# A change to a kernel

A Trainium2 kernel in Tile for eight cores. Each change is traced through the code before it is run; then its result is given, and at the end why.

## The inputs

From the reference program:

~~~python
kernel_name = 'mk_conv_seq_d2_conv_nchw256_cc1be4'
~~~

The reference program's inputs, by name, type and shape, before any split over the cores:

~~~text
x: bfloat16 [32, 256, 32, 32]
L0_conv_Wg: bfloat16 [128, 256]
L0_conv_bg: bfloat16 [128]
L0_conv_Wth: bfloat16 [128, 256]
L0_conv_bth: bfloat16 [128]
L0_conv_Wph: bfloat16 [128, 256]
L0_conv_bph: bfloat16 [128]
L0_conv_Ww: bfloat16 [256, 128]
L0_conv_bw: bfloat16 [256]
L0_conv_gamma: bfloat16 [256]
L0_conv_beta: bfloat16 [256]
L1_conv_weights: bfloat16 [256, 256, 3, 3]
L1_conv_gamma: bfloat16 [256]
L1_conv_beta: bfloat16 [256]
~~~

## The kernel

This version passes the check below.

~~~python
import math
import ml_dtypes
import numpy as np
from concourse import bass, mybir
from concourse.libnrt import (
    PhysicalAddress,
    get_dma_mask_from_physical,
    logical_to_physical_core_id,
)
BF16 = mybir.dt.bfloat16
F16 = mybir.dt.float16
F32 = mybir.dt.float32
AF = mybir.ActivationFunctionType
ALU = mybir.AluOpType
ET = mybir.EngineType
AX = mybir.AxisListType
GROUPS = [list(range(8))]
J = 4
HW = 1024
PW = 34
EPS = 1e-5
G = 4
NPIX = 32 * HW
O_X = 0
O_U = 16384
O_YP = 28672
O_ZZ = 36864
O_REC = 53248
O_P = 36864
O_TH = 69632
O_PH = 73728
O_G = 77824
O_YN = 84064
O_SGN = 90112
O_HS = 99328
O_UP = 108544
O_RAW = 117760
O_A = 127232
O_WY = 136576
O_V = 153664
O_YC = 153664
O_ZERO = 157760
def input_shard_spec():
    return {"x": (("core_a", "core_b", "hbm"), None, None, None)}
def kernel(tc, ins, outs):
    nc = tc.nc
    out = outs[0]
    x_in = ins["x"]
    eye = np.eye(128, dtype=np.float32)
    identb_d = nc.inline_tensor(eye.astype(ml_dtypes.bfloat16), name="c_identb")
    with (
        tc.sbuf_pool(name="misc", bufs=1) as misc,
        tc.sbuf_pool(name="main", bufs=1) as main,
    ):
        xall = main.tile([128, J, 2, HW], BF16, name="x", offset=O_X)
        xt = [xall[:, j] for j in range(J)]
        wsm = misc.tile([128, 3, 256], BF16, name="wsm")
        ww = misc.tile([128, 2, 128], BF16, name="ww")
        identb = misc.tile([128, 128], BF16, name="identb")
        identh = misc.tile([128, 128], F16, name="identh")
        vecb = misc.tile([128, 16], BF16, name="vecb")
        vec = misc.tile([128, 16], F32, name="vec")
        raw = [main.tile([128, 2304], BF16, name=f"raw{h}", offset=O_RAW + h * 4608) for h in range(2)]
        def xview(j):
            return x_in[j].rearrange("(k p) h w -> p k (h w)", p=128)
        nc.gpsimd.dma_start(out=identb[:], in_=identb_d[:, :])
        nc.sync.dma_start(out=wsm[:, 1, :], in_=ins["L0_conv_Wph"][:, :])
        nc.scalar.dma_start(out=wsm[:, 0, :], in_=ins["L0_conv_Wth"][:, :])
        nc.sync.dma_start(out=xt[0][:, 0, :], in_=xview(0)[:, 0, :])
        nc.scalar.dma_start(out=xt[0][:, 1, :], in_=xview(0)[:, 1, :])
        nc.sync.dma_start(out=wsm[:, 2, :], in_=ins["L0_conv_Wg"][:, :])
        with nc.allow_non_contiguous_dma("small vectors"):
            nc.gpsimd.dma_start(out=vecb[:, 0:1], in_=ins["L0_conv_bth"].rearrange("(p o) -> p o", o=1))
        nc.scalar.dma_start(out=ww[:], in_=ins["L0_conv_Ww"].rearrange("(k p) c -> p k c", p=128))
        nc.sync.dma_start(out=xt[1], in_=xview(1))
        wv = ins["L1_conv_weights"].rearrange("(k p) i a b -> k p (i a b)", p=128)
        for h in range(2):
            nc.sync.dma_start(out=raw[h][:], in_=wv[h])
        nc.sync.dma_start(out=xt[2], in_=xview(2))
        nc.sync.dma_start(out=xt[3], in_=xview(3))
        with nc.allow_non_contiguous_dma("small vectors"):
            for c, n in ((4, "L0_conv_gamma"), (6, "L0_conv_beta")):
                nc.sync.dma_start(out=vecb[:, c : c + 2], in_=ins[n].rearrange("(k p) -> p k", p=128))
            for c, n in ((8, "L1_conv_gamma"), (12, "L1_conv_beta")):
                for half in range(2):
                    nc.sync.dma_start(
                        out=vecb[half * 64 : half * 64 + 64, c : c + 4], in_=ins[n].rearrange("(g p) -> p g", p=64)
                    )
        nc.vector.tensor_copy(identh[:], identb[:])
        mhalf = misc.tile([128, 2], F32, name="mhalf")
        nc.gpsimd.memset(mhalf[:], -0.5)
        st1 = misc.tile([128, 2, 9, 6], F32, name="st1")
        mv1 = misc.tile([128, 2, 2, 2], F32, name="mv1")
        sq1 = misc.tile([128, 2, 2], F32, name="sq1")
        rcv1 = misc.tile([128, 8, 8], F32, name="rcv1")
        gl1 = misc.tile([128, 2, 2], F32, name="gl1")
        s1 = misc.tile([128, 2], F32, name="s1")
        t1 = misc.tile([128, 2], F32, name="t1")
        tmp1 = misc.tile([128, 2], F32, name="tmp1")
        nm1 = misc.tile([128, 2], F32, name="nm1")
        asum = misc.tile([128, 2], F32, name="asum")
        asp = misc.tile([128, 2, 2], F32, name="asp")
        asg = misc.tile([128, 4], F32, name="asg")
        en = misc.tile([128, 4], F32, name="en")
        acc2 = misc.tile([128, G, 2, 15], F32, name="acc2")
        acc = acc2[:, :, 0]
        nc.gpsimd.memset(acc2[:], 0.0)
        rsall = misc.tile([128, J, 8, 1], F32, name="rsall")
        inr = misc.tile([128, J * 8], F32, name="inr")
        inrb = misc.tile([128, J * 8], BF16, name="inrb")
        ones = misc.tile([128, 1], BF16, name="ones")
        flag = misc.tile([1, 1], F32, name="flag")
        nc.gpsimd.memset(ones[:], 1.0)
        diag = misc.tile([128, 2, 128], F16, name="diag")
        W1 = misc.tile([128, 3, 2, 64], BF16, name="W1")
        wT = misc.tile([128, 6, 128], BF16, name="wT")
        wwT = misc.tile([128, 2, 128], BF16, name="wwT")
        wyall = main.tile([128, J, 2, HW], F16, name="wy", offset=O_WY)
        wy = [wyall[:, j] for j in range(J)]
        U = main.tile([128, 12, 2, 256], BF16, name="U", offset=O_U)
        sgn = [main.tile([128, 9, 256], BF16, name=f"sgn{h}", offset=O_SGN + h * 4608) for h in range(2)]
        up = [main.tile([128, 2, 3, 256], BF16, name=f"up{h}", offset=O_UP + h * 3072) for h in range(2)]
        e02 = main.tile([128, 2, 3, 256], BF16, name="e02", offset=O_UP + 6144)
        def sign_weights(h, part):
            isl = slice(part * 128, part * 128 + 128)
            nc.scalar.activation(
                sgn[h][:, :, isl].rearrange("p t i -> p i t"),
                raw[h][:].rearrange("p (i t) -> p i t", t=9)[:, isl], AF.Sign,
            )
        def abs_weights(h, part):
            nc.vector.tensor_reduce(
                asp[:, h, part : part + 1], raw[h][:, part * 1152 : part * 1152 + 1152], AX.X, ALU.add,
                apply_absolute_value=True,
            )
            if part == 1:
                nc.vector.tensor_tensor(asum[:, h : h + 1], asp[:, h, 0:1], asp[:, h, 1:2], ALU.add)
        def prep_weights(h):
            nc.gpsimd.tensor_tensor(e02[:, h], sgn[h][:, 0:3], sgn[h][:, 6:9], ALU.add)
            nc.gpsimd.tensor_tensor(up[h][:, 0], e02[:, h], sgn[h][:, 3:6], ALU.add)
            nc.gpsimd.tensor_tensor(up[h][:, 1], e02[:, h], sgn[h][:, 3:6], ALU.subtract)
        def utrans(h, parts):
            for kk in parts:
                src = up[h][:, kk - 1] if kk in (1, 2) else sgn[h][:, kk * 2 : kk * 2 + 3, :]
                nc.sync.dma_start_transpose(
                    out=U[:, kk * 3 : kk * 3 + 3].rearrange("p e k o -> p (e k) o")[:, :, h * 128 : h * 128 + 128],
                    in_=src.rearrange("p e i -> p (e i)"),
                )
        def w1trans():
            nc.sync.dma_start_transpose(
                out=W1[:].rearrange("p e k o -> p (e k) o"),
                in_=sgn[0][0:64, 3:6, :].rearrange("p e i -> p (e i)"),
            )
        with tc.psum_pool(name="psA", bufs=1) as psA:
            def mm(dtype=F32, n=512):
                return psA.tile([128, n], dtype, name="mm", tag="mm", bufs=4)
            zero = main.tile([128, 512], BF16, name="zero", offset=O_ZERO)
            nc.vector.memset(zero[:], 0.0)
            def warm(n):
                ps = mm()
                for _ in range(n):
                    nc.tensor.matmul(ps[:], zero[:, :128], zero[:], start=True, stop=True)
            th, ph, gT, P, yn = {}, {}, {}, {}, {}
            def wtrans(i):
                pw = mm(BF16, 1024)
                for k in range(2):
                    nc.tensor.transpose(pw[:, k * 128 : (k + 1) * 128], wsm[:, i, k * 128 : (k + 1) * 128], identb[:])
                nc.vector.tensor_copy(wT[:, i * 2 : i * 2 + 2, :].rearrange("p a b -> p (a b)"), pw[:, :256])
            def wwtrans():
                pw = mm(BF16, 1024)
                for k in range(2):
                    nc.tensor.transpose(pw[:, k * 128 : (k + 1) * 128], ww[:, k, :], identb[:])
                nc.vector.tensor_copy(wwT[:].rearrange("p a b -> p (a b)"), pw[:, :256])
            pending = []
            def later(evacuate, wait=True):
                if wait:
                    pending.append(evacuate)
                else:
                    evacuate()
            def project(j, wi, n):
                d = ph if wi else th
                if n == 0:
                    o = (O_PH if wi else O_TH) + j % 2 * 2048
                    d[j] = main.tile([128, HW], F16, name=f"{'ph' if wi else 'th'}{j}", offset=o)
                ps = mm()
                for k in range(2):
                    nc.tensor.matmul(
                        ps[:], wT[:, wi * 2 + k, :], xt[j][:, k, n * 512 : (n + 1) * 512],
                        start=(k == 0), stop=(k == 1),
                    )
                dsl = d[j][:, n * 512 : (n + 1) * 512]
                if wi == 0 and j != 1 and j + n != 1:
                    later(lambda: nc.scalar.activation(dsl, ps[:], AF.Identity, bias=vec[:, 0:1]), j > 1)
                elif wi == 0:
                    nc.vector.tensor_scalar_add(dsl, ps[:], vec[:, 0:1])
                else:
                    nc.vector.tensor_copy(dsl, ps[:])
            def project_first():
                for wi, d in ((1, ph), (0, th)):
                    d[0] = main.tile([128, HW], F16, name=f"{'ph' if wi else 'th'}0", offset=O_PH if wi else O_TH)
                ps = [mm(), mm(), mm()]
                for k in range(2):
                    for p, (wi, n) in zip(ps, ((1, 0), (0, 0), (0, 1))):
                        nc.tensor.matmul(
                            p[:], wT[:, wi * 2 + k, :], xt[0][:, k, n * 512 : (n + 1) * 512],
                            start=(k == 0), stop=(k == 1),
                        )
                nc.vector.tensor_copy(ph[0][:, :512], ps[0][:])
                nc.scalar.activation(th[0][:, :512], ps[1][:], AF.Identity, bias=vec[:, 0:1])
                nc.vector.tensor_scalar_add(th[0][:, 512:], ps[2][:], vec[:, 0:1])
            def project_g(j, q):
                if q == 0:
                    gT[j] = main.tile([128, 8, 129], F16, name=f"g{j}", offset=O_G + j % 3 * 2080)
                    nc.gpsimd.memset(gT[j][:, :, 128:129], 1.0)
                ps = mm()
                for t in range(4):
                    m = q * 4 + t
                    for k in range(2):
                        nc.tensor.matmul(
                            ps[:, t * 128 : (t + 1) * 128], xt[j][:, k, m * 128 : (m + 1) * 128], wT[:, 4 + k, :],
                            start=(k == 0), stop=(k == 1),
                        )
                nc.vector.tensor_copy(
                    gT[j][:, q * 4 : q * 4 + 4, :128], ps[:].rearrange("p (t c) -> p t c", c=128)
                )
            def qkv(j):
                return [
                    lambda: project(j, 1, 0), lambda: project(j, 0, 0), lambda: project(j, 0, 1),
                    lambda: project(j, 1, 1), lambda: project_g(j, 0), lambda: project_g(j, 1),
                ]
            def ftile(j, m):
                if m == 0:
                    P[j] = main.tile([128, 8, HW], F16, name=f"P{j}", offset=O_P + (j % 2) * 16384)
                ps = psA.tile([128, HW], F32, name="f", tag="f", bufs=2)
                for n in range(2):
                    nc.tensor.matmul(
                        ps[:, n * 512 : (n + 1) * 512], ph[j][:, m * 128 : (m + 1) * 128],
                        th[j][:, n * 512 : (n + 1) * 512], start=True, stop=True,
                    )
                nc.scalar.activation(P[j][:, m, :], ps[:], AF.Exp)
            ypsum = {}
            def ytile(j, t):
                if t == 0:
                    yn[j] = main.tile([128, 8, 128], F16, name=f"yn{j}", offset=O_YN + (j % 2) * 2048)
                if t % 2 == 0 or (j == J - 1 and t == 7):
                    ypsum[j] = mm()
                ps = ypsum[j]
                o = (t % 2) * 129
                for m in range(8):
                    nc.tensor.matmul(
                        ps[:, o : o + 129], P[j][:, m, t * 128 : (t + 1) * 128], gT[j][:, m, :],
                        start=(m == 0), stop=(m == 7),
                    )
                last = j == J - 1 and t >= 6
                if t % 2 == 1 or last:
                    a = 0 if t % 2 == 0 or not last else 1
                    b = t % 2 + 1
                    v = ps[:, :258].rearrange("p (t c) -> p t c", c=129)[:, a:b]
                    tsl = slice(t - t % 2 + a, t + 1)
                    rs = rsall[:, j, tsl, :]
                    nc.vector.reciprocal(rs, v[:, :, 128:129])
                    nc.vector.tensor_tensor(
                        yn[j][:, tsl, :], v[:, :, :128], rs.broadcast_to([128, b - a, 128]), ALU.mult
                    )
            yc = {}
            def ytrans(j, n, tiles=range(4), eng="v"):
                a, b = tiles[0] * 128, tiles[-1] * 128 + 128
                if tiles[0] == 0:
                    yc[j, n] = main.tile([128, 512], F16, name=f"yc{j}{n}", offset=O_YC + (j * 2 + n) % 4 * 1024)
                if eng == "d":
                    nc.sync.dma_start_transpose(
                        out=yc[j, n][:].rearrange("p (t q) -> p t q", t=4),
                        in_=yn[j][:, n * 4 : n * 4 + 4, :].rearrange("p t c -> p (t c)"),
                    )
                    return
                pt = mm(F16, 1024)
                for t in tiles:
                    nc.tensor.transpose(pt[:, t * 128 : (t + 1) * 128], yn[j][:, n * 4 + t, :], identh[:])
                if eng == "v":
                    nc.vector.tensor_copy(yc[j, n][:, a:b], pt[:, a:b])
                else:
                    nc.scalar.copy(yc[j, n][:, a:b], pt[:, a:b])
            def wyout(j, n):
                for h in range(2):
                    ps = mm()
                    nc.tensor.matmul(ps[:], wwT[:, h, :], yc[j, n][:], start=True, stop=True)
                    nc.vector.bn_stats(st1[:, h, j * 2 + n, :], ps[:])
                    later(lambda h=h, ps=ps: nc.scalar.copy(wy[j][:, h, n * 512 : (n + 1) * 512], ps[:]))
            def fbank(dtype=F32, n=HW):
                return psA.tile([128, n], dtype, name="f", tag="f", bufs=2)
            def wyout_late(j, n, a, b):
                w = b - a
                if w == 512:
                    part = [fbank()[:, :w] for _ in range(2)]
                elif w > 256:
                    part = [mm()[:, :w] for _ in range(2)]
                else:
                    ps = mm()
                    part = [ps[:, h * w : h * w + w] for h in range(2)]
                for h in range(2):
                    nc.tensor.matmul(part[h], wwT[:, h, :], yc[j, n][:, a:b], start=True, stop=True)
                slot = 7 if a else 5 + n * (j * 2 + n == 7)
                def stats(h):
                    if (j, n) == (J - 1, 0):
                        junk = misc.tile([128, 512], F16, name="sq", tag="sq", bufs=1)
                        nc.scalar.activation(
                            wy[j][:, h, :512], part[h], AF.Copy, accum_out=sq1[:, h, 0:1])
                        nc.scalar.activation(junk[:], part[h], AF.Square, accum_out=sq1[:, h, 1:2])
                        if h == 1:
                            nc.gpsimd.tensor_scalar_mul(mv1[:, 1], sq1[:], 1.0 / 3584.0)
                        return
                    nc.vector.bn_stats(st1[:, h, slot, :], part[h])
                    if w > 256:
                        nc.scalar.copy(wy[j][:, h, n * 512 + a : n * 512 + b], part[h])
                    elif h == 1:
                        nc.scalar.copy(
                            wy[j][:, :, n * 512 + a : n * 512 + b], ps[:, : 2 * w].rearrange("p (h c) -> p h c", h=2))
                return lambda: stats(0), lambda: stats(1)
            def in_range():
                r = rsall[:].rearrange("p a b c -> p (a b c)")
                nc.gpsimd.tensor_scalar(inr[:], r, 1.0 / 60000.0, 1.0 / 64.0, ALU.max, ALU.min)
                nc.gpsimd.tensor_tensor(inr[:], inr[:], r, ALU.subtract)
                nc.gpsimd.tensor_tensor(inrb[:], inr[:], inr[:], ALU.mult)
            def count_flag(ps):
                nc.tensor.matmul(ps[0:1, : J * 8], ones[:], inrb[:], start=True, stop=True)
            def set_flag(ps):
                nc.vector.tensor_scalar(
                    inr[0:1, :], ps[0:1, : J * 8], 0.0, 0.0, ALU.not_equal, ALU.add, accum_out=flag[:])
            def shift1(k):
                nc.vector.scalar_tensor_tensor(
                    t1[:, k : k + 1], nm1[:, k : k + 1], s1[:, k : k + 1], vec[:, 6 + k : 7 + k], ALU.mult, ALU.add
                )
            def local_stats():
                for h in range(2):
                    nc.vector.bn_aggr(mv1[:, 0, h, :], st1[:, h, 0:8, :].rearrange("p a b -> p (a b)"))
                nc.vector.tensor_tensor(tmp1[:], mv1[:, 0, :, 0], mv1[:, 0, :, 0], ALU.mult)
                nc.vector.tensor_tensor(mv1[:, 0, :, 1], tmp1[:], mv1[:, 0, :, 1], ALU.add)
            def safe_rest():
                for h in range(2):
                    nc.vector.bn_aggr(sq1[:, h, :], st1[:, h, 8, :])
                nc.vector.tensor_tensor(tmp1[:], sq1[:, :, 0], sq1[:, :, 0], ALU.mult)
                nc.vector.tensor_tensor(sq1[:, :, 1], tmp1[:], sq1[:, :, 1], ALU.add)
                nc.vector.tensor_scalar_mul(mv1[:, 1], sq1[:], 1.0 / 7.0)
            def unsafe():
                return nc.values_load(flag[:].bitcast(mybir.dt.int32), min_val=0, max_val=0x7F800000) != 0
            def safe_attention(scratch, scores):
                o = 158784
                thf = main.tile([128, HW], F32, name="thf", offset=o)
                phf = main.tile([128, HW], F32, name="phf", offset=o + 4096)
                Ps = main.tile([128, HW], F16, name="Ps", offset=o + 8192)
                PT = main.tile([128, 8, 128], F16, name="PT", offset=o + 10240)
                gs = main.tile([128, 8, 128], F16, name="gs", offset=o + 12288)
                ys = main.tile([128, HW], F16, name="ys", offset=o + 14336)
                ycs = main.tile([128, 512], F16, name="ycs", offset=o + 16384)
                xs = main.tile([128, 2, HW], BF16, name="xs", offset=o + 17408)
                tht = main.tile([128, 128], F32, name="tht", offset=o + 21504)
                mx = misc.tile([128, 3], F32, name="mx")
                p0, p1 = scratch[0][:], scratch[1][:]
                p0h = p0.bitcast(F16)
                ps2 = scores[:]
                xf = xall[:].rearrange("p j k n -> p (j k n)")
                wyf = wyall[:].rearrange("p j k n -> p (j k n)")
                stf = st1[:].rearrange("p h a b -> p h (a b)")
                with tc.For_i(0, J) as j:
                    nc.vector.tensor_copy(xs[:].rearrange("p k n -> p (k n)"), xf[:, bass.ds(j * 2048, 2048)])
                    for wi, d in ((0, thf), (1, phf)):
                        for n in range(2):
                            for k in range(2):
                                nc.tensor.matmul(
                                    p0, wT[:, wi * 2 + k, :], xs[:, k, n * 512 : (n + 1) * 512],
                                    start=(k == 0), stop=(k == 1),
                                )
                            nsl = slice(n * 512, (n + 1) * 512)
                            if wi == 0:
                                nc.vector.tensor_scalar_add(d[:, nsl], p0, vec[:, 0:1])
                            else:
                                nc.vector.tensor_copy(d[:, nsl], p0)
                    for m in range(8):
                        for k in range(2):
                            nc.tensor.matmul(
                                p1[:, m % 4 * 128 : m % 4 * 128 + 128],
                                xs[:, k, m * 128 : (m + 1) * 128], wT[:, 4 + k, :],
                                start=(k == 0), stop=(k == 1),
                            )
                        if m % 4 == 3:
                            nc.vector.tensor_copy(gs[:, m - 3 : m + 1, :].rearrange("p t c -> p (t c)"), p1)
                    with tc.For_i(0, HW, 128) as t:
                        nc.vector.tensor_copy(tht[:], thf[:, bass.ds(t, 128)])
                        for n in range(2):
                            nsl = slice(n * 512, (n + 1) * 512)
                            nc.tensor.matmul(ps2[:, nsl], tht[:], phf[:, nsl], start=True, stop=True)
                        nc.vector.tensor_reduce(mx[:, 0:1], ps2, AX.X, ALU.max)
                        nc.vector.tensor_scalar_mul(mx[:, 0:1], mx[:, 0:1], -1.0)
                        nc.scalar.activation(Ps[:], ps2, AF.Exp, bias=mx[:, 0:1], accum_out=mx[:, 1:2])
                        for m in range(8):
                            nc.tensor.transpose(
                                p0h[:, m * 128 : (m + 1) * 128], Ps[:, m * 128 : (m + 1) * 128], identh[:]
                            )
                        nc.vector.tensor_copy(PT[:].rearrange("p a b -> p (a b)"), p0h)
                        for m in range(8):
                            nc.tensor.matmul(p1[:, :128], PT[:, m, :], gs[:, m, :], start=(m == 0), stop=(m == 7))
                        nc.vector.reciprocal(mx[:, 2:3], mx[:, 1:2])
                        nc.vector.tensor_scalar_mul(ys[:, bass.ds(t, 128)], p1[:, :128], mx[:, 2:3])
                    for n in range(2):
                        for t in range(4):
                            q = n * 4 + t
                            nc.tensor.transpose(
                                p0h[:, t * 128 : (t + 1) * 128], ys[:, q * 128 : (q + 1) * 128], identh[:]
                            )
                        nc.vector.tensor_copy(ycs[:], p0h[:, :512])
                        for h in range(2):
                            nc.tensor.matmul(p1, wwT[:, h, :], ycs[:], start=True, stop=True)
                            nc.vector.bn_stats(stf[:, h, bass.ds(j * 12 + n * 6, 6)], p1)
                            if n == 0:
                                nc.vector.bn_stats(st1[:, h, 8, :], p1)
                            else:
                                nc.vector.bn_stats(st1[:, h, 6, :], p1[:, :256])
                                nc.vector.bn_stats(st1[:, h, 7, :], p1[:, 256:])
                            nc.scalar.copy(wyf[:, bass.ds(j * 2048 + (h * HW + n * 512), 512)], p1)
            with tc.manual_schedule(engines={ET.PE, ET.Activation, ET.DVE, ET.SP}):
                nc.scalar.activation(tmp1[:], mhalf[:], AF.Exp)
                warm(6)
                wtrans(1)
                wtrans(0)
                nc.vector.tensor_copy(vec[:, 0:1], vecb[:, 0:1])
                project_first()
                wtrans(2)
                project(0, 1, 1)
                fill = qkv(0)[4:] + [wwtrans] + qkv(1)
                for m in range(8):
                    ftile(0, m)
                    for piece in fill[: 2 if m < 2 else 1]:
                        piece()
                    fill = fill[2 if m < 2 else 1 :]
                abs_weights(0, 0)
                assert not fill
                for j in range(J - 1):
                    fill = {t: [] for t in range(8)}
                    if j + 2 < J:
                        for t, piece in zip((0, 2, 4, 5, 1, 7), qkv(j + 2)):
                            fill[t].append(piece)
                    if j > 0:
                        fill[3].append(lambda: wyout(j - 1, 1))
                    fill[3].append(lambda: ytrans(j, 0, eng="d"))
                    fill[7].append(lambda: wyout(j, 0))
                    if j < 2:
                        fill[7].insert(0, lambda: ytrans(j, 1, eng="d"))
                    if j < 2:
                        fill[1].append(lambda: sign_weights(j, 0))
                        fill[5].append(lambda: sign_weights(j, 1))
                        fill[7].append(lambda: prep_weights(j))
                        fill[7].append(lambda: utrans(j, (0, 3)))
                        if j == 0:
                            fill[7].append(w1trans)
                        fill[4].append(lambda: abs_weights(j, 1))
                    if j > 0:
                        fill[5].append(lambda: utrans(j - 1, (1, 2)))
                    if j == 1:
                        fill[0].append(lambda: abs_weights(1, 0))
                    for t in range(8):
                        ftile(j + 1, t)
                        while pending:
                            pending.pop(0)()
                            if j == 2:
                                break
                        ytile(j, t)
                        for piece in fill[t]:
                            piece()
                j = J - 1
                ytile(j, 0)
                ytrans(j - 1, 1)
                while pending:
                    pending.pop(0)()
                ytile(j, 1)
                ytile(j, 2)
                nc.vector.memset(rcv1[:], 0.0)
                late = wyout_late(j - 1, 1, 0, 512)
                late[0]()
                ytile(j, 3)
                ytile(j, 4)
                late[1]()
                ytile(j, 5)
                ytrans(j, 0, eng="s")
                ytile(j, 6)
                ytile(j, 7)
                in_range()
                ytrans(j, 1, (0, 1, 2), eng="s")
                late = wyout_late(j, 0, 0, 512)
                ytrans(j, 1, (3,), eng="v")
                for piece in late:
                    piece()
                late = wyout_late(j, 1, 0, 384)
                late[0]()
                rest = wyout_late(j, 1, 384, 512)
                flag_ps = mm()
                count_flag(flag_ps)
                late[1]()
                rest[0]()
                set_flag(flag_ps)
                rest[1]()
                local_stats()
                scratch = [mm(), mm()]
                scores = fbank()
                idle = mm()
                nc.tensor.matmul(idle[:], zero[:, :128], zero[:], start=True, stop=True)
                with tc.If(unsafe(), preferred_fallthrough_block=False):
                    safe_attention(scratch, scores)
                    local_stats()
                    safe_rest()
                for _ in range(5):
                    nc.tensor.matmul(idle[:], zero[:, :128], zero[:], start=True, stop=True)
            nc.vector.tensor_copy(vec[:, 4:16], vecb[:, 4:16])
            nc.vector.tensor_scalar_mul(vec[:, 4:6], vec[:, 4:6], math.sqrt(64.0 / 7.0))
            nc.vector.tensor_scalar_mul(vec[:, 8:12], vec[:, 8:12], math.sqrt(NPIX))
            with tc.collective(replica_groups=GROUPS, shared_outs=[rcv1[:]], sems=48) as cc:
                inc = cc.remote_dma_broadcast_einops(
                    rcv1[:], mv1[:].rearrange("p v a b -> p (v a b)"), remote_sem=cc.sems[0], repeat="R p f -> S p R f"
                )
                cc.wait_inc(cc.sems[0], inc, acquire=[rcv1[:]])
            with nc.allow_non_contiguous_dma("small vectors"):
                for half in range(2):
                    for q in range(2):
                        nc.gpsimd.dma_start(
                            out=asg[half * 64 : half * 64 + 64, q::2], in_=asum[q * 64 : q * 64 + 64, :]
                        )
            nc.gpsimd.tensor_scalar_mul(asg[:], asg[:], 1.0 / (2304.0 * math.sqrt(EPS * NPIX)))
            nc.gpsimd.tensor_tensor(asg[:], asg[:], asg[:], ALU.mult)
            with tc.manual_schedule(engines={ET.DVE}):
                nc.vector.tensor_reduce(
                    gl1[:].rearrange("p a b -> p (a b)"), rcv1[:].rearrange("p r (v f) -> p f (r v)", v=2), AX.X, ALU.add
                )
                nc.vector.scalar_tensor_tensor(
                    tmp1[:], gl1[:, :, 0], -7.0 / 64.0, gl1[:, :, 0], ALU.mult, ALU.mult
                )
                nc.vector.tensor_tensor(tmp1[:], tmp1[:], gl1[:, :, 1], ALU.add)
                nc.vector.tensor_scalar(tmp1[:], tmp1[:], 0.0, 64.0 / 7.0 * EPS, ALU.max, ALU.add)
                nc.gpsimd.tensor_tensor(tmp1[:], tmp1[:], mhalf[:], ALU.pow)
                nc.vector.tensor_scalar_mul(nm1[:], gl1[:, :, 0], -7.0 / 64.0)
                nc.vector.tensor_copy(wwT[0:1, 0, 0:1], identb[0:1, 0:1])
                nc.vector.tensor_tensor(s1[:], tmp1[:], vec[:, 4:6], ALU.mult)
        V = {}
        at = {}
        for j in range(J):
            for k in range(2):
                o = (O_A if j < 2 else O_RAW) + (j % 2 * 2 + k) * 2336
                at[j, k] = main.tile([128, PW * PW], BF16, name=f"a{j}{k}", offset=o)
                nc.gpsimd.memset(at[j, k][:], 0.0)
        rec = [main.tile([128, 7, 512], BF16, name=f"rec{i}", offset=O_REC + i * 7168) for i in range(12)]
        zz = main.tile([128, G, J, 512], BF16, name="zz", offset=O_ZZ)
        with tc.psum_pool(name="psB", bufs=1) as psB:
            def bank():
                return psB.tile([128, 512], F32, name="M", tag="M", bufs=8)
            def aview(j, k):
                return at[j, k][:].rearrange("p (h w) -> p h w", w=PW)
            vt = {}
            def normalise(j, k):
                slot = (j * 2 + k) % 3
                if slot == 2:
                    vt[j, k] = misc.tile([128, HW], F16, name="vt", tag="vt", bufs=1)
                else:
                    o = O_YP + 4096 + slot * 2048
                    vt[j, k] = main.tile([128, HW], F16, name=f"vt{j}{k}", offset=o)
                nc.vector.tensor_scalar(
                    vt[j, k][:], wy[j][:, k, :], s1[:, k : k + 1], t1[:, k : k + 1], ALU.mult, ALU.add)
            def residual(j, k):
                z = xt[j][:, k, :]
                nc.vector.tensor_tensor(z, vt[j, k][:], z, ALU.add)
                if j > 0:
                    nc.scalar.activation(
                        aview(j, k)[:, 1:33, 1:33], z.rearrange("p (h w) -> p h w", w=32), AF.Sign)
                for half in range(2):
                    for q in range(2):
                        nc.sync.dma_start(
                            out=zz[half * 64 : half * 64 + 64, k * 2 + q, j, :],
                            in_=xt[j][q * 64 : q * 64 + 64, k, half * 512 : half * 512 + 512],
                        )
            def sign_first():
                zp = {}
                for k in range(2):
                    for n in range(2):
                        zp[k, n] = bank()
                        nc.tensor.matmul(
                            zp[k, n][:], identb[:], xt[0][:, k, n * 512 : (n + 1) * 512], start=True, stop=False)
                for k in range(2):
                    nc.vector.tensor_scalar_mul(diag[:, k, :], identh[:], s1[:, k : k + 1])
                    shift1(k)
                    for n in range(2):
                        nc.tensor.matmul(
                            zp[k, n][:], diag[:, k, :], wy[0][:, k, n * 512 : (n + 1) * 512], start=False, stop=True)
                        nc.scalar.activation(
                            aview(0, k)[:, 1 + n * 16 : 17 + n * 16, 1:33],
                            zp[k, n][:].rearrange("p (h w) -> p h w", w=32), AF.Sign, bias=t1[:, k : k + 1])
            def wino_in(j, k, c, eng):
                if j not in V:
                    V[j] = main.tile([128, 2, 4, 16, PW], BF16, name=f"V{j}", offset=O_V + j * 8704)
                a = aview(j, k)
                d = [a[:, i : i + 31 : 2, :] for i in range(4)]
                p, q, op = ((0, 2, ALU.subtract), (1, 2, ALU.add), (2, 1, ALU.subtract), (1, 3, ALU.subtract))[c]
                eng.tensor_tensor(V[j][:, k, c], d[p], d[q], op)
            def ypt(g, j):
                return main.tile([128, 512], F16, name=f"yp{g}{j}", offset=O_YP + (g % 2) * 4096 + j * 1024)
            yp = {}
            def conv_direct(g, j):
                assert g == 0
                ps = bank()
                i = 0
                for k in range(2):
                    a = aview(j, k)
                    for ky in range(3):
                        for kx in range(3):
                            w = W1[:, kx, k, :] if ky == 1 else U[:, (9 if ky else 0) + kx, k, 0:64]
                            for half in range(2):
                                nc.tensor.matmul(
                                    ps[half * 64 : half * 64 + 64, :], w,
                                    a[:, half * 16 + ky : half * 16 + ky + 16, kx : kx + 32],
                                    start=(i == 0), stop=(i == 17), tile_position=(0, 64 * half),
                                )
                            i += 1
                y = yp[g, j] = ypt(g, j)
                nc.scalar.activation(y[:], ps[:], AF.Copy, accum_out=acc[:, g, 2 * j : 2 * j + 1])
                sq = misc.tile([128, 512], F16, name="sq", tag="sq", bufs=1)
                nc.scalar.activation(sq[:], ps[:], AF.Square, accum_out=acc[:, g, 8 + j : 9 + j])
            M, c1 = {}, {}
            def conv_pe(g, j):
                for pair in ((1, 2), (0, 3)):
                    ps = bank()
                    for o, kk in enumerate(pair):
                        M[g, j, kk] = ps[:, o * 256 : o * 256 + 256]
                        i = 0
                        for k in range(2):
                            for kx in range(3):
                                for half in range(2):
                                    nc.tensor.matmul(
                                        ps[half * 64 : half * 64 + 64, o * 256 : o * 256 + 256],
                                        U[:, kk * 3 + kx, k, g * 64 : g * 64 + 64],
                                        V[j][:, k, kk, half * 8 : half * 8 + 8, kx : kx + 32],
                                        start=(i == 0), stop=(i == 5), tile_position=(0, 64 * half),
                                    )
                                i += 1
                    if pair == (1, 2):
                        c1[g, j] = misc.tile([128, 512], F16, name="c1", tag="c1", bufs=3)
                        nc.scalar.activation(c1[g, j][:], ps[:], AF.Copy, scale=0.5)
            def swap_halves(g):
                for half in range(2):
                    nc.vector.tensor_copy(
                        acc2[half * 64 : half * 64 + 64, g, 1, :], acc2[64 - half * 64 : 128 - half * 64, g, 0, :])
            def conv_out(g, j):
                c = c1[g, j]
                ca = misc.tile([128, 512], F16, name="ca", tag="ca", bufs=1)
                y = yp[g, j] = ypt(g, j)
                yv = y[:].rearrange("p (t r w) -> p t r w", r=2, w=32)
                def r8(ap):
                    return ap.rearrange("p (t w) -> p t w", w=32)
                nc.vector.tensor_tensor(ca[:, :256], c[:, :256], c[:, 256:], ALU.add)
                nc.vector.tensor_tensor(ca[:, 256:], c[:, :256], c[:, 256:], ALU.subtract)
                nc.vector.scalar_tensor_tensor(
                    yv[:, :, 0, :], r8(ca[:, :256]), 0.0, r8(M[g, j, 0]), ALU.add, ALU.add,
                    accum_out=acc[:, g, 2 * j : 2 * j + 1],
                )
                nc.vector.scalar_tensor_tensor(
                    yv[:, :, 1, :], r8(ca[:, 256:]), 0.0, r8(M[g, j, 3]), ALU.add, ALU.subtract,
                    accum_out=acc[:, g, 2 * j + 1 : 2 * j + 2],
                )
                if j == (0 if g else J - 1):
                    sqv = misc.tile([128, 8, 32], F16, name="sqv", tag="sqv", bufs=1)
                    nc.vector.scalar_tensor_tensor(
                        sqv[:], yv[:, :, 1, :], 1.0, yv[:, :, 1, :], ALU.mult, ALU.mult, accum_out=acc[:, g, 14:15])
                    sq = misc.tile([128, 256], F16, name="sq", tag="sqh", bufs=1)
                    nc.scalar.activation(
                        sq[:].rearrange("p (t w) -> p t w", w=32), yv[:, :, 0, :], AF.Square,
                        accum_out=acc[:, g, 8 + j : 9 + j])
                else:
                    sq = misc.tile([128, 512], F16, name="sq", tag="sq", bufs=1)
                    nc.scalar.activation(sq[:], y[:], AF.Square, accum_out=acc[:, g, 8 + j : 9 + j])
            phase = tc.manual_schedule(engines={ET.PE, ET.Activation, ET.DVE, ET.Pool})
            phase.__enter__()
            def wino_all(j):
                for k in range(2):
                    wino_in(j, k, 3, nc.gpsimd)
                for c in (1, 2, 0):
                    for k in range(2):
                        wino_in(j, k, c, nc.vector)
            sign_first()
            halves = [(j, k) for j in range(1, J) for k in range(2)]
            normalise(*halves[0])
            for i in range(4):
                normalise(*halves[i + 1])
                residual(*halves[i])
            nc.vector.reciprocal(en[:], asg[:])
            for d in range(2):
                nc.gpsimd.tensor_scalar_mul(acc[:, :, 12 + d], en[:], 1.0 / 32)
            residual(3, 0)
            conv_direct(0, 0)
            wino_all(1)
            normalise(3, 1)
            residual(3, 1)
            conv_pe(0, 1)
            wino_all(2)
            conv_pe(0, 2)
            wino_all(3)
            for c in (3, 0):
                for k in range(2):
                    wino_in(0, k, c, nc.gpsimd)
            conv_out(0, 1)
            conv_pe(0, 3)
            conv_out(0, 2)
            conv_out(0, 3)
            normalise(0, 0)
            swap_halves(0)
            residual(0, 0)
            order = [1, 2, 3, 0]
            for g in range(G):
                rcv2 = misc.tile([128, 8, 2, 15], F32, name=f"rcv2{g}")
                gl2 = misc.tile([128, 2], F32, name=f"gl2{g}")
                tm2 = misc.tile([128, 2], F32, name=f"tm2{g}")
                s2 = misc.tile([128, 1], F32, name=f"s2{g}")
                t2 = misc.tile([128, 1], F32, name=f"t2{g}")
                slots = [(g * 4 + j) % 12 for j in range(J)]
                if g:
                    swap_halves(g)
                with tc.collective(
                    replica_groups=GROUPS, shared_outs=[rcv2[:]], sems=1, stream="stats"
                ) as cc:
                    inc = cc.remote_dma_broadcast_einops(
                        rcv2[:].rearrange("p r s f -> p r (s f)"), acc2[:, g].rearrange("p s f -> p (s f)"),
                        remote_sem=cc.sems[0], repeat="R p f -> S p R f",
                    )
                    cc.wait_inc(cc.sems[0], inc, acquire=[rcv2[:]])
                with tc.collective(
                    replica_groups=GROUPS, shared_outs=[rec[s][:] for s in slots], sems=2 * J + 2, stream=f"ship{g % 2}",
                    alternate_barrier_sems=True,
                ) as cc:
                    if g + 1 < G:
                        conv_pe(g + 1, order[0])
                    nc.vector.tensor_reduce(
                        gl2[:, 0:1], rcv2[:, :, :, 0:8].rearrange("p r s f -> p (r s) f"), AX.XY, ALU.add
                    )
                    nc.vector.tensor_reduce(
                        gl2[:, 1:2], rcv2[:, :, :, 8:15].rearrange("p r s f -> p (r s) f"), AX.XY, ALU.add
                    )
                    nc.vector.scalar_tensor_tensor(
                        tm2[:, 1:2], gl2[:, 0:1], -1.0 / NPIX, gl2[:, 0:1], ALU.mult, ALU.mult
                    )
                    nc.vector.tensor_scalar(
                        tm2[:, 1:2], tm2[:, 1:2], gl2[:, 1:2], en[:, g : g + 1], ALU.add, ALU.max)
                    nc.gpsimd.tensor_tensor(tm2[:, 1:2], tm2[:, 1:2], mhalf[:, 0:1], ALU.pow)
                    nc.vector.tensor_scalar_mul(tm2[:, 0:1], gl2[:, 0:1], -1.0 / NPIX)
                    nc.vector.tensor_tensor(s2[:], tm2[:, 1:2], vec[:, 8 + g : 9 + g], ALU.mult)
                    nc.vector.scalar_tensor_tensor(
                        t2[:], tm2[:, 0:1], s2[:], vec[:, 12 + g : 13 + g], ALU.mult, ALU.add
                    )
                    for j in order:
                        vb = misc.tile([128, 512], BF16, name="vb", tag="vb", bufs=3)
                        if j % 2 == 1:
                            nc.vector.tensor_scalar(vb[:], yp[g, j][:], s2[:], t2[:], ALU.mult, ALU.add)
                        else:
                            nc.scalar.activation(vb[:], yp[g, j][:], AF.Identity, bias=t2[:], scale=s2[:])
                        o = zz[:, g, j, :]
                        nc.vector.tensor_tensor(o, vb[:], o, ALU.add)
                    ship(tc, cc, out, zz, rec, slots, g, order)
                if g == 0:
                    normalise(0, 1)
                    residual(0, 1)
                    for c in (1, 2):
                        for k in range(2):
                            wino_in(0, k, c, nc.vector)
                if g + 1 < G:
                    for i in range(J):
                        if i + 1 < J:
                            conv_pe(g + 1, order[i + 1])
                        conv_out(g + 1, order[i])
            phase.__exit__(None, None, None)
def ship(tc, cc, out, zz, rec, slots, g, order):
    nc = tc.nc
    csl = slice(g * 64, (g + 1) * 64)
    for arm in tc.SwitchCoreId([ET.Pool, ET.SP], n=128):
        r = arm.logical % 8
        base = arm.logical - r
        phys = [logical_to_physical_core_id(base + q, arm.node_id_4) for q in range(8)]
        masks = [None] + [get_dma_mask_from_physical(phys[q], phys[0]) for q in range(1, 8)]
        bits = [0] + [m.bit_count() for m in masks[1:]]
        near = [q for q in range(1, 8) if bits[q] == 16]
        far = [q for q in range(1, 8) if bits[q] != 16]
        if r == 0:
            cc.wait_entry_barrier(synchronizes=[])
            ov = out.rearrange("(r j) c a b -> j c r (a b)", j=J)
            for j in order:
                eng = nc.sync if j in order[:2] else nc.gpsimd
                eng.dma_start(
                    out=ov[j, csl, 0].rearrange("c (h n) -> h c n", h=2),
                    in_=zz[:, g, j],
                )
            for j in order:
                for q, ranks in enumerate((near, far)):
                    assert ranks == list(range(ranks[0], ranks[-1] + 1))
                    rsl = slice(ranks[0] - 1, ranks[-1])
                    dst = rec[slots[j]][:, rsl]
                    cc.wait_inc(cc.sems[2 * j + q], sum(bits[a] for a in ranks), acquire=[dst])
                    for half in range(2):
                        nc.sync.dma_start(
                            out=ov[j, csl, ranks[0] : ranks[-1] + 1, half * 512 : half * 512 + 512],
                            in_=rec[slots[j]][half * 64 : half * 64 + 64, rsl],
                        )
        else:
            pa = PhysicalAddress.from_phys(phys[0], node_id=arm.node_id_4)
            for j in order:
                cc.remote_dma(
                    rec[slots[j]][:, r - 1, :], zz[:, g, j, :],
                    remote_sem=cc.sems[2 * j + (r in far)], pid=pa.pnc, routing_id=pa.rid,
                    dma_engine_mask=masks[r], local_sem=cc.sems[2 * J + (r in far)],
                )
            cc.wait_inc(
                cc.sems[2 * J + (r in far)], J * bits[r], acquire_for_writing=[zz[:, g]],
                block_collective=(g == G - 1),
            )
~~~

## The check

Each version is built for the chip and then run in the instruction-level simulator with its race detector on. The run must end, and the outputs must be finite and agree with the reference within bounds. A version can fail by a data race, a semaphore race, a deadlock, NaN or inf, wrong values, a read of memory that it has not written, or a refusal by the build. The simulator fills memory that was never written with NaN and refuses most reads of bytes that still belong to an earlier tile. Tile gives a tile its slot at its first write; tiles of one tag take their slots in the order in which the code first writes them, while other ready work may be reordered; a deadlock over slots is found when the kernel is built.

## Change 1, to the kernel above

~~~diff
--- before.py
+++ after.py
@@ -705,11 +705,11 @@
             conv_out(0, 2)
             conv_out(0, 3)
             normalise(0, 0)
-            swap_halves(0)
             residual(0, 0)
             order = [1, 2, 3, 0]
             for g in range(G):
-                rcv2 = misc.tile([128, 8, 2, 15], F32, name=f"rcv2{g}")
+                shape = [128, 8, 2, 15] if g else [128, 2, 8, 15]
+                rcv2 = misc.tile(shape, F32, name=f"rcv2{g}")
                 gl2 = misc.tile([128, 2], F32, name=f"gl2{g}")
                 tm2 = misc.tile([128, 2], F32, name=f"tm2{g}")
                 s2 = misc.tile([128, 1], F32, name=f"s2{g}")
@@ -717,13 +717,25 @@
                 slots = [(g * 4 + j) % 12 for j in range(J)]
                 if g:
                     swap_halves(g)
+                if g == 1:
+                    normalise(0, 1)
+                    residual(0, 1)
                 with tc.collective(
                     replica_groups=GROUPS, shared_outs=[rcv2[:]], sems=1, stream="stats"
                 ) as cc:
-                    inc = cc.remote_dma_broadcast_einops(
-                        rcv2[:].rearrange("p r s f -> p r (s f)"), acc2[:, g].rearrange("p s f -> p (s f)"),
-                        remote_sem=cc.sems[0], repeat="R p f -> S p R f",
-                    )
+                    inc = 0
+                    if g:
+                        inc += cc.remote_dma_broadcast_einops(
+                            rcv2[:].rearrange("p r s f -> p r (s f)"), acc2[:, g].rearrange("p s f -> p (s f)"),
+                            remote_sem=cc.sems[0], repeat="R p f -> S p R f",
+                        )
+                    else:
+                        for dst in range(2):
+                            for src in range(2):
+                                inc += cc.remote_dma_broadcast_einops(
+                                    rcv2[dst * 64 : dst * 64 + 64, src], acc[src * 64 : src * 64 + 64, g, :],
+                                    remote_sem=cc.sems[0], repeat="R p f -> S p R f",
+                                )
                     cc.wait_inc(cc.sems[0], inc, acquire=[rcv2[:]])
                 with tc.collective(
                     replica_groups=GROUPS, shared_outs=[rec[s][:] for s in slots], sems=2 * J + 2, stream=f"ship{g % 2}",
@@ -732,10 +744,10 @@
                     if g + 1 < G:
                         conv_pe(g + 1, order[0])
                     nc.vector.tensor_reduce(
-                        gl2[:, 0:1], rcv2[:, :, :, 0:8].rearrange("p r s f -> p (r s) f"), AX.XY, ALU.add
+                        gl2[:, 0:1], rcv2[:, :, :, 0:8].rearrange("p a b f -> p (a b) f"), AX.XY, ALU.add
                     )
                     nc.vector.tensor_reduce(
-                        gl2[:, 1:2], rcv2[:, :, :, 8:15].rearrange("p r s f -> p (r s) f"), AX.XY, ALU.add
+                        gl2[:, 1:2], rcv2[:, :, :, 8:15].rearrange("p a b f -> p (a b) f"), AX.XY, ALU.add
                     )
                     nc.vector.scalar_tensor_tensor(
                         tm2[:, 1:2], gl2[:, 0:1], -1.0 / NPIX, gl2[:, 0:1], ALU.mult, ALU.mult
@@ -750,7 +762,7 @@
                     )
                     for j in order:
                         vb = misc.tile([128, 512], BF16, name="vb", tag="vb", bufs=3)
-                        if j % 2 == 1:
+                        if j == order[0]:
                             nc.vector.tensor_scalar(vb[:], yp[g, j][:], s2[:], t2[:], ALU.mult, ALU.add)
                         else:
                             nc.scalar.activation(vb[:], yp[g, j][:], AF.Identity, bias=t2[:], scale=s2[:])
@@ -758,8 +770,6 @@
                         nc.vector.tensor_tensor(o, vb[:], o, ALU.add)
                     ship(tc, cc, out, zz, rec, slots, g, order)
                 if g == 0:
-                    normalise(0, 1)
-                    residual(0, 1)
                     for c in (1, 2):
                         for k in range(2):
                             wino_in(0, k, c, nc.vector)
~~~

### Trace

1. Hunks in order.
 - Hunk 1 removes `swap_halves(0)` before the group loop. `rcv2` for g=0 becomes `[128, 2, 8, 15]`; g≥1 keeps `[128, 8, 2, 15]`. Both are 240 fp32 elements per partition.
 - Hunk 2 adds `if g == 1: normalise(0, 1); residual(0, 1)` ahead of the g=1 stats collective. It also replaces g=0's single broadcast with four 64-partition broadcasts into `rcv2[dst half, src]`, all on `cc.sems[0]`.
 - Hunk 3 renames the rearrange axes of the two reduces.
 - Hunk 4 turns the `vb` choice into `j == order[0]`, so j=1 goes to DVE and j=2, 3, 0 go to ACT.
 - Hunk 5 removes `normalise(0, 1)` and `residual(0, 1)` from the end of the g=0 trip, where they stood before the `wino_in(0, k, c)` calls and before `conv_out(1, ·)`.

2. Group 0 statistics. `acc = acc2[:, :, 0]`, so `acc[src*64 : src*64+64, 0, :]` is `[64, 15]`. The destination `rcv2[dst*64 : dst*64+64, src]` is `[64, 8, 15]`, which matches "p f" spread over 8 ranks. The four (dst, src) pairs cover partitions 0-63 and 64-127 with src 0 and 1, so all 240 elements of each partition are written. Is anything lost without the swap? Before, partition p received its own half in s=0 and the other half in s=1. Now it receives lower and upper halves at src=0 and 1. The sum over both is the same up to rounding order. `acc2[:, 0, 1]` is no longer read for g=0. Closed on values.

3. Semaphore of group 0. `inc` starts at 0, gathers the four returned counts, and the wait is `cc.wait_inc(cc.sems[0], inc, acquire=[rcv2[:]])`. It waits for the whole sum, so no partial set meets it. The Trainium skill warns that an intermediate DMA count does not identify landed bytes; only the full total is used here. How the builder handles cross-half partitions in the broadcast is not printed, so nothing rests on it.

4. Reduces. For g=0 `rcv2[:, :, :, 0:8]` is `[128, 2, 8, 8]`; merging a and b gives `[128, 16, 8]`. For g≥1 it is `[128, 8, 2, 8]`, again 16 by 8. Columns 8:15 give 16 by 7. Outputs remain `[128, 1]`. Closed.

5. The `vb` choice. For j=3 the DVE instruction becomes `nc.scalar.activation(vb[:], yp[g, j][:], AF.Identity, bias=t2[:], scale=s2[:])`, with SBUF operands and `[128,1]` pointers, which ACT accepts. The ring has `bufs=3` and each `vb` is consumed by the DVE add right after it in program order: trip 4 needs trip 1's add, which comes earlier on DVE. Closed. A consequence to carry on: for `vb`, `yp[1,2]` and `yp[1,3]` are now both read by ACT, and only once `s2` and `t2` of g=1 exist.

6. The move: are the consumers of `residual(0, 1)` still served? It writes `xt[0][:, 1]` and then `zz[..., k*2+q, 0, :]` with k=1, that is zz groups 2 and 3. Those are first used in the g=2 trip, after the new place. The `wino_in(0, 1, c)` reads use `at[0, 1]`, which `sign_first` fills, and `residual` skips its Sign for j=0. Closed.

7. The move: where does `normalise(0, 1)` put its tile? `slot = (0*2+1) % 3 = 1`, so `o = O_YP + 4096 + 1*2048 = 28672 + 6144 = 34816`. The tile is `[128, 1024]` F16, 2048 bytes, hence bytes 34816 to 36864. Who else lives there? `ypt(g, j)` uses `O_YP + (g % 2)*4096 + j*1024`. For g=1:
 - j=0: 32768 to 33792
 - j=1: 33792 to 34816
 - j=2: 34816 to 35840
 - j=3: 35840 to 36864
So `vt01` covers exactly `yp12` and `yp13`.

8. Order in the former code. At the end of trip g=0, `normalise(0, 1)` and `residual(0, 1)` ran first, so `vt01` was written and read before `conv_out(1, 2)` and `conv_out(1, 3)` took the bytes. Earlier holders of slot 1 are (2,0) and (3,1), each read by a residual before the group loop. Tiles of g=0 end at 32768. No conflict there.

9. Order in the new code. Trip g=0 ends with `conv_out(g + 1, order[i])` for j = 1, 2, 3, 0, so `yp12` and `yp13` are written and are live. Trip g=1 then issues on DVE: `swap_halves(1)`, the `normalise(0, 1)` write of `vt01`, the residual add, and after the collective the reduces, `tm2`, `s2`, `t2`. Only afterwards do the ACT reads `activation(vb[:], yp[1, 2][:], ...)` and `yp[1, 3]` occur. Are there other reads that end those tiles earlier? The Square activations in `conv_out` read them earlier, but the `vb` reads are further accessors.

10. Does the write wait or overwrite? Tile releases a tile once all of its accessors are done, and `vt01` takes its bytes at its first write. The range is held by `yp12` and `yp13`, so `normalise(0, 1)` needs their release, which needs the ACT `vb` reads of g=1. Those need `s2` and `t2`, which come from DVE instructions after `normalise(0, 1)`. Could DVE run the later ones first? `phase = tc.manual_schedule(engines={ET.PE, ET.Activation, ET.DVE, ET.Pool})` is still open, so DVE keeps the written order; VectorE's queue is strict FIFO in the Trainium skill as well. The cycle is: `vt01` write → release of `yp12`/`yp13` → ACT `vb` reads → `s2`/`t2` → DVE behind the `vt01` write.

11. Could it instead appear as a read of bytes of another tile? That would need the fixed-offset tile to be placed while its predecessor has outstanding accessors. The release rule covers every accessor, later ones included, so the placement blocks first. Would the `vb` change matter? With the old `j % 2` choice, j=3 would be read by DVE later in its own order and j=2 by ACT; the cycle exists either way.

12. The other groups: for g=2 and g=3 no new tile enters the `O_YP` region besides `yp`, and `yp[3, ·]` follows `yp[1, ·]` as before. The deleted `swap_halves(0)` leaves no wait behind. Nothing further found.

13. Weighing: the statistics rewrite and the engine choice hold up. The moved `normalise(0, 1)` claims bytes 34816 to 36864 while `yp12` and `yp13` await reads that depend on later DVE work. This holds on every schedule and should stop the build as a slot deadlock. The less likely face of the same fault is a refused read of overwritten `yp` bytes.

Verdict before the run: it deadlocks (chance of passing: 4 in 100).

### Result

The version deadlocked.

~~~text
concourse.bass_interp.DeadlockException: Deadlock detected!
Tile vt01_2801 (needed by I-2802, InstTensorScalarPtr from kernel.py::562) is waiting for a slot of tag 'offset=34816 bytes=2048 bufs=1 align_bytes=32' of pool 'main' (bufs=1); live tiles on the bytes of that tag's free slots: yp12_2717, yp13_2777.
Tile M_4143 (needed by I-4144, InstMatmult from kernel.py::632) is waiting for a slot of tag 'M' (without tag= or offset=, a tile's tag is its name) of pool 'psB' (bufs=8); all of that tag's slots are held by M_2843, M_3913, M_3940, M_3973, M_4000, M_4033, M_4060, M_4116.
If the tiles on a line above must be live at the same time, raise bufs= for their tag or give some of them another tag.
If tiles on the same bytes must be live at the same time, give one of them other bytes, for example with offset= or a larger ring window.
Core 0, ins I-2803, InstTensorTensor from kernel.py::566 deadlocked waiting for instruction I-2802, InstTensorScalarPtr from kernel.py::562 to complete in instruction I-2803
Core 0, ins I-2804, InstDMACopy from kernel.py::572 deadlocked waiting for instruction I-2803, InstTensorTensor from kernel.py::566 to complete in instruction I-2804
Core 0, ins I-2805, InstDMACopy from kernel.py::572 deadlocked waiting for instruction I-2803, InstTensorTensor from kernel.py::566 to complete in instruction I-2805
Core 0, ins I-2868, InstTensorReduce from kernel.py::746 deadlocked waiting for instruction I-2803, InstTensorTensor from kernel.py::566 to start in instruction I-2868
Core 0, ins I-2869, InstTensorReduce from kernel.py::749 deadlocked waiting for instruction I-2868, InstTensorReduce from kernel.py::746 to start in instruction I-2869
Core 0, ins I-2870, InstTensorScalarPtr from kernel.py::752 deadlocked waiting for instruction I-2868, InstTensorReduce from kernel.py::746 to complete in instruction I-2870
[cut]
~~~

## Trying a fix

Steps 7 to 10 found this fault: vt01_2801, first written by I-2802 at offset 34816 with 2048 bytes, waits for live yp12_2717 and yp13_2777. I-2868, the first statistics reduce, stands behind I-2803 on DVE. The waiting M_4143 of psB is likely a consequence.

~~~diff
--- before.py
+++ after.py
@@ -554,5 +554,5 @@
             vt = {}
             def normalise(j, k):
-                slot = (j * 2 + k) % 3
+                slot = 2 if (j, k) == (0, 1) else (j * 2 + k) % 3
                 if slot == 2:
                     vt[j, k] = misc.tile([128, HW], F16, name="vt", tag="vt", bufs=1)
~~~

The moved normalise(0, 1) now takes the one-buffer tag vt in misc, away from every yp tile. Its earlier users, (1, 0) and (2, 1), are read by residuals before the group loop, so the slot is free and no space is added. The later last read of wy[0] still precedes the group 2 shipment, whose rec[11] covers part of it. The main remaining risk is a fault in the four-part broadcast that the deadlock hid. Chance of passing: 87 in 100.

The patched version passed the check.

The pass confirms that the other bytes for `vt01` remove the deadlock and that the four-part broadcast hides no fault in the simulator; the patched version was not run on a chip. The patch cures the fault for the check and gives up no part of the change. Calling `normalise(0, 1)` and `residual(0, 1)` after the `ship` of g=1, before `conv_out(2, ...)`, would be another place, untried. The `vb` hunk was not tested alone.

## Why change 1 failed

The deciding rule is Tile's: a tile's bytes stay held until all its accessors are done, and a new tile on them waits at its first write. The message shows that wait, with `yp12` and `yp13` as the live tiles. In the passing kernel the same call stood before `conv_out(1, ...)`, so `vt01` was written and read before the `yp` tiles took its bytes.

On a chip. The build stops while the instructions are being ordered, so no program exists and nothing reaches a chip.

The trace in hindsight. The forecast was right, with the real cause. Steps 7, 9 and 10 decided it: the byte arithmetic, the DVE order, then the cycle, of which the printed part of the message shows the `vt01` wait and the DVE instructions behind it; the ACT reads are not in that part. Step 8 is sound on the former order, and its list of earlier slot-1 holders, (2,0) and (3,1), recounts as 4 % 3 = 1 and 7 % 3 = 1.

The result settles step 11's main question: placement blocks and no overwritten bytes are read. It does not test step 2's sums or step 3's count; the patched version, which keeps both and passes, supports them. Step 3 left open the builder's unprinted broadcast handling, and said so. Step 11's remark that the old `j % 2` choice would also deadlock was not run.

To carry over. When a call that first writes a fixed-offset tile is moved on an engine kept in written order, compute its bytes and list the tiles live there at the new place; check whether their last reads need work queued behind the moved call.
